# A change to a kernel

A Trainium2 kernel in raw Bass. Each change is traced through the code before it is run; then its result is given, and at the end why.

## The inputs

From the reference program:

~~~python
kernel_name = 'mk_adaln_d1_jaxref_r4_9dfe2f'
~~~

The reference program's inputs, by name, type and shape:

~~~text
L0_attn_x: float32 [4, 512, 512]
L0_attn_wq_down: float32 [512, 192]
L0_attn_wq_up: float32 [192, 2048]
L0_attn_wq_rope: float32 [192, 1024]
L0_attn_wkv_down: float32 [512, 128]
L0_attn_wk_up: float32 [128, 2048]
L0_attn_wv_up: float32 [128, 2048]
L0_attn_wk_rope: float32 [512, 64]
L0_attn_wo: float32 [2048, 512]
L0_ffn_router_w: float32 [16, 512]
L0_ffn_w_gate: float32 [16, 512, 352]
L0_ffn_w_up: float32 [16, 512, 352]
L0_ffn_w_down: float32 [16, 352, 512]
L0_ffn_sh_gate: float32 [512, 1408]
L0_ffn_sh_up: float32 [512, 1408]
L0_ffn_sh_down: float32 [1408, 512]
L0_ffn_sh_gate_w: float32 [512, 1]
L0_c: float32 [4, 512]
L0_wmod: float32 [512, 3072]
~~~

## The kernel

This version passes the check below. Parts that the changes do not touch are left out, as marked.

~~~python
from contextlib import ExitStack
import concourse.bass as bass
from concourse import mybir
F32 = mybir.dt.float32
F32R = mybir.dt.float32r
BF16 = mybir.dt.bfloat16
U32 = mybir.dt.uint32
I32 = mybir.dt.int32
ALU = mybir.AluOpType
ACT = mybir.ActivationFunctionType
AX = mybir.AxisListType
P = 128
B, L, H = 4, 512, 512
NH, HD, RD = 16, 128, 64
QR, KVR = 192, 128
E, TOPK, IM, ISH = 16, 4, 352, 1408
N = B * L
KC = H // P
TT = L // P
NT = N // P
# ... lines 21 to 25 left out
HG = 4
NG = NH // HG
# ... lines 28 to 30 left out
RW = E + 1
TS = 256
TILES = N * TOPK // TS + E
CHUNKS = TILES * TS // P
IC = [(0, 128), (128, 128), (256, 96)]
NI = len(IC)
WIDTH = [max(256, (i + 1) * P) for i in range(TT)]
def r32(ap):
    return ap.bitcast(F32)
# ... lines 40 to 43 left out
def hold(eng, sem, value, passed):
    eng.wait_ge(sem, value)
    eng.sem_inc(passed, 1)
def setup_block(nc, t, d):
    with ExitStack() as ctx:
        def sb(name, shape, dt=F32):
            return ctx.enter_context(nc.sbuf_tensor(name, shape, dt))
        def sem(name):
            return ctx.enter_context(nc.semaphore(name))
# ... lines 53 to 72 left out
        ps = ctx.enter_context(nc.psum_tensor("ps_setup", [P, 8, 512], F32))
# ... lines 74 to 80 left out
        wo_loaded = [sem(f"wo_loaded{quarter}") for quarter in range(NG)]
# ... lines 82 to 110 left out
        def load_wo(sp, quarter):
            first = quarter * HG
            sp.dma_start(wo[:, first % (2 * HG):first % (2 * HG) + HG, :],
                         d["wo"].rearrange("(h p) n -> p h n", p=HD)[:, first:first + HG, :]).then_inc(
                wo_loaded[quarter], 16)
        @block.sync
        def _(sp):
# ... lines 118 to 127 left out
            for h in range(NH):
# ... lines 129 to 131 left out
                sp.dma_start(r32(d["head_w"][h]), r32(head_w[:, h % 2, :, :].rearrange("p s c -> p (s c)"))).then_inc(
# ... lines 133 to 136 left out
            for par in range(2):
                sp.wait_ge(head_stored[par], 16 * NH // 2)
# ... lines 139 to 157 left out
        def _(act):
# ... lines 159 to 171 left out
            for dst, src, at, width in pieces:
                act.dma_start(down_raw[:, :, dst:dst + width], src[:, :, at:at + width]).then_inc(down_loaded, 16)
            act.dma_start(rw_row[0:E, :], d["router_w"]).then_inc(router_loaded, 16)
            act.dma_start(rw_row[E:RW, :], d["sh_gate_w"].rearrange("n a -> a n")).then_inc(router_loaded, 16)
            for name in ("rope_q", "rope_kc", "rope_ks"):
                act.dma_start(t[name][:, :], d[name]).then_inc(tables_loaded, 16)
            for h in range(NH):
# ... lines 179 to 182 left out
                nc.scalar.activation(head_w[:, h % 2, 2, :], ps[:, M_PS[h % 2], P:2 * P], ACT.Copy).then_inc(m_hi, 1)
                act.wait_ge(o_mm, h + 1)
                nc.scalar.activation(t["wo_hi"][:, h, :], ps[:, O_PS[h % 2], :], ACT.Copy).then_inc(o_hi, 1)
# ... lines 186 to 193 left out
        def turn(pe, h):
            if h % (NH // 2) == 0:
                pe.wait_ge(up_loaded[h // (NH // 2)], 64)
            if h >= 2:
                pe.wait_ge(turned_copied, h - 1)
            cols = slice(h * HD, (h + 1) * HD)
            bank = T_PS[h % 2]
            ident = t["ident"]
            nc.tensor.transpose(ps[:, bank, 0:P], wq_up[:, cols], ident[:, :])
            nc.tensor.transpose(ps[:, bank, P:P + QX], wq_up1[:, cols], ident[0:QX, 0:QX])
            nc.tensor.transpose(ps[:, bank, P + QX:2 * P], wq_up1[:, cols], ident[0:QX, 0:QX])
            nc.tensor.transpose(ps[:, bank, 2 * P:3 * P], wk_up[:, cols], ident[:, :])
            nc.tensor.transpose(ps[:, bank, 3 * P:4 * P], wv_up[:, cols], ident[:, :]).then_inc(turned, 1)
        @block.tensor
        def _(pe):
# ... lines 209 to 215 left out
            for h in range(NH):
# ... lines 217 to 226 left out
                if h % HG == 0:
                    pe.wait_ge(wo_loaded[h // HG], 16)
# ... lines 229 to 253 left out
        def split_products(dve, h):
            dve.wait_ge(m_hi, h + 1)
            nc.vector.tensor_tensor(head_w[:, h % 2, 1, :], ps[:, M_PS[h % 2], 0:P], r32(head_w[:, h % 2, 0, :]),
                                    ALU.subtract).then_inc(m_lo, 1)
            nc.vector.tensor_tensor(head_w[QX:P, h % 2, 2, :], ps[QX:P, M_PS[h % 2], P:2 * P],
                                    r32(head_w[QX:P, h % 2, 2, :]), ALU.subtract).then_inc(m_lo, 1)
            dve.wait_ge(rope_hi, h + 1)
            for half in range(2):
                out = slice(half * RD, (half + 1) * RD)
                nc.vector.tensor_tensor(head_w[QX:P, h % 2, 5, out], wqr1[QX:P, h * RD:(h + 1) * RD],
                                        r32(head_w[QX:P, h % 2, 5, out]), ALU.subtract).then_inc(rope1_lo, 1)
            dve.wait_ge(o_hi, h + 1)
            nc.vector.tensor_tensor(t["wo_lo"][:, h, :], ps[:, O_PS[h % 2], :], r32(t["wo_hi"][:, h, :]),
                                    ALU.subtract).then_inc(o_lo, 1)
        def take_mod(dve, j):
# ... lines 269 to 281 left out
            nc.vector.scalar_tensor_tensor(gate_abs[:, :], gate_row[:, :], -1.0, gate_row[:, :],
                                           ALU.mult, ALU.max).then_inc(gate_step, 1)
            nc.vector.tensor_scalar(gate_sgn[:, :], gate_row[:, :], 0.0, 2.0, ALU.is_ge,
                                    ALU.mult).then_inc(gate_step, 1)
# ... lines 286 to 288 left out
            nc.vector.scalar_tensor_tensor(mod_rows[:, half, :], gate_sgn[:, :], -1.0, gate_abs[:, :],
                                           ALU.add, ALU.mult).then_inc(gates_ready, 1)
        @block.vector
        def _(dve):
# ... lines 293 to 296 left out
            nc.vector.reciprocal(c_silu[:, :], c_silu[:, :]).then_inc(c_step, 1)
            dve.wait_ge(c_step, 2)
            nc.vector.tensor_tensor(c_silu[:, :], c_row[:, :], c_silu[:, :], ALU.mult).then_inc(c_step, 1)
# ... lines 300 to 305 left out
            for h in range(NH):
# ... lines 307 to 314 left out
                if h == NMOD + 1:
                    dve.wait_ge(router_mm, 1)
                    nc.vector.tensor_copy(t["router_T"][:, :, :].rearrange("p k e -> p (k e)"),
                                          ps[:, R_PS, 0:KC * RW]).then_inc(router_ready, 1)
# ... lines 319 to 322 left out
                if 2 <= h <= KC + 1:
                    dve.wait_ge(down_hi, h - 1)
                    nc.vector.tensor_tensor(t["down_lo"][:, h - 2, :], down_raw[:, h - 2, :],
                                            r32(t["down_hi"][:, h - 2, :]), ALU.subtract).then_inc(down_lo, 1)
            split_products(dve, NH - 1)
def attention_block(nc, t, d):
    with ExitStack() as ctx:
        def sb(name, shape, dt=F32):
            return ctx.enter_context(nc.sbuf_tensor(name, shape, dt))
        def sem(name):
# ... lines 333 to 347 stand in the diff
        q0_lo = sb("q0_lo", [P, L], F32R)
        q1_hi2 = sb("q1_hi2", [P, L], F32R)
        q1_lo = sb("q1_lo", [QX, L], F32R)
        kv_hi = sb("kv_hi", [P, L], F32R)
        kv_lo = sb("kv_lo", [P, L], F32R)
        kr_hi = sb("kr_hi", [P, L], F32R)
        kr_lo = sb("kr_lo", [P, L], F32R)
# ... lines 355 to 358 left out
        mod2 = r32(qc_hi[:, :, :])
        qc_lo = sb("qc_lo", [P, 2, L], F32R)
        qr_full = sb("qr_full", [P, L])
        qr_hi = sb("qr_hi", [P, 2, L], F32R)
        qr_lo = sb("qr_lo", [P, 2, L], F32R)
        mx = sb("mx", [P, 2, TT])
        nmx = sb("nmx", [P, 2, TT])
        sums = sb("sums", [P, 2, TT])
# ... lines 367 to 372 stand in the diff
        PROJ = [0, 1, 6, 7, 2]
        x_loaded = sem("x_loaded")
        ga_loaded = sem("ga_loaded")
        head_loaded = [sem(f"head_loaded{par}") for par in range(2)]
        x1_stored = sem("x1_stored")
        h2_stored = sem("h2_stored")
        mod_loaded = sem("mod_loaded")
        scaled_ready = sem("scaled_ready")
        rows_ready = sem("rows_ready")
        stats_ready = sem("stats_ready")
        mv_ready = sem("mv_ready")
# ... lines 384 to 390 stand in the diff
        h_hi_ready = sem("h_hi_ready")
        h_lo_ready = sem("h_lo_ready")
        proj_mm = sem("proj_mm")
        lat_hi = sem("lat_hi")
        lat_lo = sem("lat_lo")
        kv_full_ready = sem("kv_full_ready")
        kr_parts = sem("kr_parts")
# ... lines 398 to 400 left out
        zeros_ready = sem("zeros_ready")
        passed = {name: sem(f"passed_{name}") for name in ("sp", "pool", "dve", "act")}
        qr_mm = sem("qr_mm")
        qc_mm = sem("qc_mm")
        qr_full_ready = sem("qr_full_ready")
        qr_hi_ready = sem("qr_hi_ready")
        qr_lo_ready = sem("qr_lo_ready")
        qc_hi_ready = sem("qc_hi_ready")
        qc_lo_ready = sem("qc_lo_ready")
# ... lines 410 to 412 left out
        exp_done = sem("exp_done")
# ... lines 414 to 417 left out
        pt_lo_ready = sem("pt_lo_ready")
        ctx_mm = sem("ctx_mm")
        ctx_hi_ready = sem("ctx_hi_ready")
        ctx_lo_ready = sem("ctx_lo_ready")
        out_mm = sem("out_mm")
        gated_ready = sem("gated_ready")
# ... lines 424 to 430 stand in the diff
                for semaphore in seeded:
                    pool.sem_inc(semaphore, 1)
        def after(eng, semaphore, n):
            eng.wait_ge(semaphore, n + 1)
        block = ctx.enter_context(nc.Block())
        def steps(eng, b, step):
            step(b, 0, 0, first=True)
            with eng.Fori(0, NG - 1) as g:
# ... lines 439 to 445 stand in the diff
        def _(sp):
            def batch(b, last=False):
                hold(sp, gated_ready, 1 + b * (NG * TT), passed["sp"])
                sp.dma_start(ga_b[:, :], d["mod_rows"][bass.ds(b, 1), 0, :].to_broadcast([P, H])).then_inc(ga_loaded, 16)
                for h in range(2):
                    hold(sp, qc_mm, 1 + at_head(b, 0), passed["sp"])
                    sp.dma_start(r32(head_w[:, h, :, :].rearrange("p s c -> p (s c)")),
                                 r32(d["head_w"][h])).then_inc(head_loaded[h], 16)
                hold(sp, x1_stored, 1 + b * 16, passed["sp"])
                sp.dma_start(xt[:, :, :], d["x"][bass.ds(b, 1)].rearrange("a (t p) n -> p (a t) n", p=P)).then_inc(
                    x_loaded, 16)
                with sp.Fori(1, NH // 2) as pair:
                    for h in range(2):
                        hold(sp, qc_mm, 1 + at_head(b, pair * 2 + (h - 1)), passed["sp"])
# ... lines 460 to 469 stand in the diff
                                 ).then_inc(mod_loaded, 16)
                hold(sp, x_added, b * (NG * TT) + NG * TT, passed["sp"])
                sp.dma_start(d["x1"][bass.ds(b, 1)].rearrange("a (t p) n -> p (a t) n", p=P),
# ... lines 473 to 480 stand in the diff
            sp.dma_start(xn[:, :, :], d["x"][0].rearrange("(t p) n -> p t n", p=P)).then_inc(xn_loaded, 16)
            with sp.Fori(0, B - 1) as b:
# ... lines 483 to 504 stand in the diff
                    for tile in range(TT):
                        done = at_head(b, k) - HG + tile
# ... lines 507 to 539 stand in the diff
            def probs_high(b, k, i):
                done = at_head(b, k) * TT
                act.wait_ge(probs_T, done + (i + 1))
                if i == 0:
                    after(act, ctx_mm, at_head(b, k))
                nc.scalar.activation(pt_hi[:, 0:i + 1, i * P:(i + 1) * P],
                                     ps[:, PT, 0:(i + 1) * P].rearrange("p (k q) -> p k q", q=P),
                                     ACT.Copy).then_inc(pt_hi_ready, 1)
            def exps(b, k, par, i):
                act.wait_ge(nmx_ready, at_head(b, k) * TT + (i + 1))
# ... lines 550 to 556 stand in the diff
                    if not first:
                        probs_high(b, k - 1, i)
                    if not tail:
                        exps(b, k, j % 2, i)
                if not first:
                    after(act, ctx_mm, at_head(b, k))
# ... lines 563 to 572 stand in the diff
                act.wait_ge(v_T, b + 1)
# ... lines 574 to 592 stand in the diff
            def queries(b, k, par):
                n = at_head(b, k)
                pe.wait_ge(head_loaded[par], n * 8 + (16 - 8 * par))
                for bank, slot, mm, free in ((QRP, 3, qr_mm, qr_full_ready), (QC, 0, qc_mm, qc_lo_ready)):
# ... lines 597 to 603 left out
            def score(b, k, par, i, first):
                n = at_head(b, k)
                if i == 0:
                    after(pe, qc_lo_ready, n + 1)
                    after(pe, qr_lo_ready, n + 1)
                after(pe, exp_done, n * TT if first else n * TT + (i + 1 - TT))
# ... lines 610 to 626 left out
            def context(b, k):
# ... lines 628 to 632 left out
                for c in range(1, TT):
                    first_q = min(c, TT - 2) * P
                    three(nc, ps[:, CT, first_q:], v_hi[:, c, :], v_lo[:, c, :], pt_hi[:, c, first_q:],
                          pt_lo[:, c, first_q:], False, False)
                nc.tensor.matmul(ps[:, CT, :], v_lo[:, 0, :], pt_hi[:, 0, :], start=False,
                                 stop=True).then_inc(ctx_mm, 1)
            def project_out(b, k):
                n = at_head(b, k)
                after(pe, ctx_lo_ready, n)
                for tile in range(TT):
                    bank = PT + tile % 2
                    if tile >= 2:
                        after(pe, gated_ready, n - HG + (tile - 1))
                    for j in range(HG):
                        q = slice(tile * P, (tile + 1) * P)
                        head = bass.ds(k + (j - HG), 1) if not isinstance(k, int) else slice(k + j - HG, k + j - HG + 1)
                        w_hi, w_lo = (t[w][:, head, :].rearrange("p a n -> p (a n)") for w in ("wo_hi", "wo_lo"))
                        nc.tensor.matmul(ps[:, bank, :], ctx_hi[:, j, q], w_hi, start=(j == 0), stop=False)
                        nc.tensor.matmul(ps[:, bank, :], ctx_hi[:, j, q], w_lo, start=False, stop=False)
# ... lines 652 to 658 stand in the diff
                    if not first:
                        turn_probs(b, k - 1, (j - 1) % 2, i, after_out=(j == 1 and i == 0))
                    if not tail:
                        score(b, k, j % 2, i, first)
                if not first:
# ... lines 664 to 674 stand in the diff
                    cols = slice(m * P, (m + 1) * P)
                    for c in range(KC):
                        last = three(nc, ps[:, bank, :], t["down_hi"][:, c, cols], t["down_lo"][:, c, cols],
                                     h_hi[:, c, :], h_lo[:, c, :], c == 0, c == KC - 1)
# ... lines 679 to 742 stand in the diff
                n = at_head(b, k)
                dve.wait_ge(qr_mm, n + 1)
                after(dve, qr_lo_ready, n)
                nc.vector.tensor_tensor(qr_full[:, :], ps[:, QRP, :], t["rope_q"][:, :], ALU.mult).then_inc(
                    qr_full_ready, 1)
                after(dve, qr_full_ready, n + 1)
                nc.vector.tensor_copy(qr_hi[:, par, :], qr_full[:, :]).then_inc(qr_hi_ready, 1)
                dve.wait_ge(qc_hi_ready, n + 1)
                low(qc_lo[:, par, :], ps[:, QC, :], qc_hi[:, par, :], qc_lo_ready)
            def probs_low(b, k, i):
                dve.wait_ge(pt_hi_ready, at_head(b, k) * TT + (i + 1))
                out = (slice(None), slice(0, i + 1), slice(i * P, (i + 1) * P))
                low(pt_lo[out], ps[:, PT, 0:(i + 1) * P].rearrange("p (k q) -> p k q", q=P), pt_hi[out],
                    pt_lo_ready)
            def maxima(b, k, par, i):
                done = at_head(b, k) * TT
                dve.wait_ge(scores_mm, done + (i + 1))
                nc.vector.reduce_max(mx[:, par, i:i + 1], ps[:, S0 + i, 0:(i + 1) * P], AX.X).then_inc(mx_ready, 1)
                dve.wait_ge(mx_ready, done + (i + 1))
                nc.vector.tensor_scalar(nmx[:, par, i:i + 1], mx[:, par, i:i + 1], -SCALE, None,
                                        ALU.mult).then_inc(nmx_ready, 1)
            def normalize(b, k, par, i):
                done = at_head(b, k) * TT
                after(dve, exp_done, done + (i + 1))
                nc.vector.reciprocal(rsum[:, par, i:i + 1], sums[:, par, i:i + 1]).then_inc(rsum_ready, 1)
# ... lines 768 to 774 stand in the diff
                    if not first:
                        probs_low(b, k - 1, i)
                    if not tail:
                        maxima(b, k, j % 2, i)
                        if i > 0:
# ... lines 780 to 788 stand in the diff
                        after(dve, out_mm, done + 1)
                        if tile >= 2:
                            dve.wait_ge(x_added, done - 1)
                        nc.vector.tensor_tensor(gated[:, tile % 2, :], ps[:, PT + tile % 2, :], ga_b[:, :],
# ... lines 793 to 820 stand in the diff
                dve.wait_ge(ga_loaded, b * 16 + 16)
# ... lines 822 to 828 stand in the diff
            return outer.enter_context(nc.sbuf_tensor(name, shape, dt))
        t = {"logits": sb("logits", [P, NT, RW])}
        with ExitStack() as attn:
            def sa(name, shape, dt=F32):
                t[name] = attn.enter_context(nc.sbuf_tensor(name, shape, dt))
            sa("ident", [P, P])
            sa("eps", [P, 1])
# ... lines 836 to 838 left out
            sa("rope_kc", [P, L])
            sa("rope_ks", [P, L])
            sa("mod", [P, B, 2 * KC])
            sa("router_T", [P, KC, RW])
# ... lines 843 to 857 left out
        "before": np.tile(np.tril(np.ones((E, E), np.float32), -1).reshape(1, -1), (P, 1)),
# ... lines 859 to 869 left out
def route_block(nc, t, d):
    with ExitStack() as ctx:
        def sb(name, shape, dt=F32):
            return ctx.enter_context(nc.sbuf_tensor(name, shape, dt))
        def sem(name):
            return ctx.enter_context(nc.semaphore(name))
        expert_ids = sb("expert_ids", [P, E])
        before = sb("before", [P, E, E])
# ... lines 878 to 883 left out
        probs = sb("router_probs", [P, NT, E])
# ... lines 885 to 903 left out
        ps = ctx.enter_context(nc.psum_tensor("ps_route", [P, 2, 512], F32))
# ... lines 905 to 929 left out
        def _(act):
# ... lines 931 to 933 left out
            nc.scalar.activation(probs[:, :, :], probs[:, :, :], ACT.Exp).then_inc(exp_ready, 1)
# ... lines 935 to 942 left out
        def _(dve):
            done = [0]
            def step(ins):
                done[0] += 1
                ins.then_inc(step_done, 1)
                dve.wait_ge(step_done, done[0])
# ... lines 949 to 952 left out
            nc.vector.tensor_tensor(probs[:, :, :], logits, wide(top_logit[:, :]), ALU.subtract).then_inc(
# ... lines 954 to 976 left out
            nc.vector.tensor_tensor(member[:, :, :], member[:, :, :], chosen[:, 3, :, :], ALU.add).then_inc(
# ... lines 978 to 1012 left out
def shared_block(nc, t, d):
    with ExitStack() as ctx:
        def sb(name, shape, dt=F32):
            return ctx.enter_context(nc.sbuf_tensor(name, shape, dt))
        def sem(name):
            return ctx.enter_context(nc.semaphore(name))
        acc = t["acc"]
        h_hi = sb("h2_hi", [P, KC, N], F32R)
        h_lo = sb("h2_lo", [P, KC, N], F32R)
# ... lines 1022 to 1031 left out
        ps = ctx.enter_context(nc.psum_tensor("ps_shared", [P, 8, 512], F32))
# ... lines 1033 to 1047 left out
        def _(sp):
# ... lines 1049 to 1054 left out
            for part, name in ((h_hi, "h2_hi"), (h_lo, "h2_lo")):
                for b in range(B):
                    cols = slice(b * L, (b + 1) * L)
                    sp.dma_start(r32(part[:, :, cols]), r32(d[name][:, :, cols].rearrange("c p n -> p c n"))).then_inc(
# ... lines 1059 to 1062 left out
        def _(pool):
# ... lines 1064 to 1068 left out
            for s in range(NS):
# ... lines 1070 to 1076 left out
                nc.gpsimd.tensor_tensor(dn_lo[:, par, :, :], dn_raw[:, :, :], r32(dn_hi[:, par, :, :]),
                                        ALU.subtract).then_inc(w_lo_ready, 1)
                for tb in range(B):
                    for i, (_, rows) in enumerate(IC):
                        m = (s * B + tb) * NI + i
                        pool.wait_ge(act_hi_ready, m + 1)
                        nc.gpsimd.tensor_tensor(act_lo[0:rows, i, :], act_full[0:rows, m % 2, :],
                                                r32(act_hi[0:rows, i, :]), ALU.subtract).then_inc(act_lo_ready, 1)
# ... lines 1085 to 1088 left out
        def _(act):
            for m in range(NS * B * NI):
                i, (_, rows) = m % NI, IC[m % NI]
                act.wait_ge(up_mm, m + 1)
                nc.scalar.activation(silu[0:rows, m % 2, :], ps[0:rows, 2 * (m % 2), :], ACT.Silu).then_inc(
# ... lines 1094 to 1097 left out
                nc.scalar.activation(act_hi[0:rows, i, :], act_full[0:rows, m % 2, :], ACT.Copy).then_inc(
# ... lines 1099 to 1129 left out
        def _(dve):
            for s in range(NS):
# ... lines 1132 to 1139 left out
                for tb in range(B):
                    for i, (_, rows) in enumerate(IC):
# ... lines 1142 to 1145 left out
                        nc.vector.tensor_tensor(act_full[0:rows, m % 2, :], silu[0:rows, m % 2, :],
                                                ps[0:rows, 2 * (m % 2) + 1, :], ALU.mult).then_inc(act_full_ready, 1)
                    for i in range(TT):
                        tile = tb * TT + i
                        done = s * B * TT + tile
                        dve.wait_ge(down_mm, done + 1)
                        weight = t["shared_weight"][:, tile:tile + 1]
                        if s == 0:
                            nc.vector.tensor_scalar(acc[:, tile, :], ps[:, Y + i, :], weight, None,
                                                    ALU.mult).then_inc(y_added, 1)
                        else:
                            dve.wait_ge(y_added, done - B * TT + 1)
                            nc.vector.scalar_tensor_tensor(acc[:, tile, :], ps[:, Y + i, :], weight, acc[:, tile, :],
                                                           ALU.mult, ALU.add).then_inc(y_added, 1)
def routed_block(nc, t, d):
    with ExitStack() as ctx:
        def sb(name, shape, dt=F32):
            return ctx.enter_context(nc.sbuf_tensor(name, shape, dt))
        def sem(name):
            return ctx.enter_context(nc.semaphore(name))
# ... lines 1166 to 1171 left out
        h_hi = sb("h_tile_hi", [P, KC, TS], F32R)
        h_lo = sb("h_tile_lo", [P, KC, TS], F32R)
# ... lines 1174 to 1184 left out
        ps = ctx.enter_context(nc.psum_tensor("ps_routed", [P, 8, 512], F32))
# ... lines 1186 to 1197 left out
        h_hi_ready = sem("h_tile_hi_ready")
        h_lo_ready = sem("h_tile_lo_ready")
# ... lines 1200 to 1206 left out
        passed = {name: sem(f"passed2_{name}") for name in ("sp", "pool")}
        seeded = (gu_lo_ready, dn_lo_ready, turned, h_lo_ready, act_full_ready, act_lo_ready, down_mm,
                  y_ready, *y_stored)
        with nc.Block() as seeds:
            @seeds.gpsimd
            def _(pool):
                for semaphore in seeded:
                    pool.sem_inc(semaphore, 2)
        def after(eng, semaphore, n):
            eng.wait_ge(semaphore, n + 2)
        block = ctx.enter_context(nc.Block())
        def tiles(eng, body):
# ... lines 1219 to 1240 left out
        def _(pool):
            def gather(j, par):
# ... lines 1243 to 1248 left out
                for s in range(S):
                    nc.gpsimd.indirect_dma_start(
                        rows_in[:, par, s, :], None, d["h2_rows"],
                        bass.IndirectOffsetOnAxis(ap=index[:, par, 2 * s:2 * s + 1], axis=0)).then_inc(gathered[par], 16)
            def gu_low(j, par, c):
                pool.wait_ge(gu_hi_ready, j * KC + (c + 1))
                ins = nc.gpsimd.tensor_tensor(gu_lo[:, par, c, :], gu_raw[:, par, c, :], r32(gu_hi[:, par, c, :]),
# ... lines 1256 to 1258 left out
            def act_low(j, i):
                rows = IC[i][1]
# ... lines 1261 to 1311 left out
        def _(pe):
            def turn(j, par):
                pe.wait_ge(gathered[par], of_parity(j, par, 16 * S))
                after(pe, h_lo_ready, (j - 1) * 2 + 2)
                for c in range(KC):
                    for s in range(S):
                        at = (c % 2) * TS + s * P
                        last = nc.tensor.transpose(ps[:, T + c // 2, at:at + P],
                                                   rows_in[:, par, s, c * P:(c + 1) * P], ident[:, :])
                last.then_inc(turned, 1)
# ... lines 1322 to 1347 left out
        def _(dve):
# ... lines 1349 to 1357 left out
            def h_low(j):
                for half in range(2):
                    dve.wait_ge(h_hi_ready, j * 2 + (half + 1))
                    out = (slice(None), slice(2 * half, 2 * half + 2))
                    nc.vector.tensor_tensor(h_lo[out].rearrange("p c n -> p (c n)"), ps[:, T + half, :],
                                            r32(h_hi[out].rearrange("p c n -> p (c n)")),
                                            ALU.subtract).then_inc(h_lo_ready, 1)
            def activate(j, i):
                rows = IC[i][1]
# ... lines 1367 to 1394 left out
def combine_block(nc, t, d):
    with ExitStack() as ctx:
        def sb(name, shape, dt=F32):
            return ctx.enter_context(nc.sbuf_tensor(name, shape, dt))
        def sem(name):
            return ctx.enter_context(nc.semaphore(name))
# ... lines 1401 to 1410 left out
        def tokens(ap, b):
# ... lines 1412 to 1449 left out
        def sb(name, shape, dt=F32):
            t[name] = ctx.enter_context(nc.sbuf_tensor(name, shape, dt))
# ... lines 1452 to 1477 left out
def expert_layout(inputs):
    import numpy as np
    part = {k: np.asarray(inputs[f"L0_ffn_{k}"]) for k in ("w_gate", "w_up", "w_down", "sh_gate", "sh_up", "sh_down")}
# ... lines 1481 to 1503 left out
~~~

## The check

Each version is built for the chip and then run in the instruction-level simulator with its race detector on. The run must end, and the outputs must be finite and agree with the reference within bounds. A version can fail by a data race, a semaphore race, a deadlock, NaN or inf, wrong values, a read of memory that it has not written, or a refusal by the build. The simulator fills memory that was never written with NaN and refuses most reads of bytes that still belong to an earlier tile.

## Change 1, to the kernel above

~~~diff
--- before.py
+++ after.py
@@ -333,15 +333,16 @@
             return ctx.enter_context(nc.semaphore(name))
         xt = sb("xt", [P, TT, H])
         probs = sb("probs", [P, 2, TT, L])
-        normed, full = probs[:, 1, :, :], probs[:, 0, :, :]
+        full1 = rows = probs[:, 1, :, :]
+        full2 = probs[:, 0, :, :]
         xn = sb("xn", [P, TT, H])
         ctx_hi = sb("ctx_hi", [P, HG, L], F32R)
         ctx_lo = sb("ctx_lo", [P, HG, L], F32R)
-        h_hi, h_lo = ctx_hi, ctx_lo
+        h2_hi, h2_lo = ctx_hi, ctx_lo
         stats = sb("stats", [P, TT, 6])
-        mv = sb("mv", [P, TT, 2])
-        std = sb("std", [P, TT])
-        rstd = sb("rstd", [P, TT])
+        mv = sb("mv", [P, 2, TT, 2])
+        std = sb("std", [P, 2, TT])
+        rstd = sb("rstd", [P, 2, TT])
         mod_b = sb("mod_b", [P, 2 * KC])
         ga_b = sb("ga_b", [P, H])
         q0_hi = sb("q0_hi", [P, L], F32R)
@@ -367,6 +368,7 @@
         rsum = sb("rsum", [P, 2, TT])
         pt_hi = sb("pt_hi", [P, TT, L], F32R)
         pt_lo = sb("pt_lo", [P, TT, L], F32R)
+        h_hi, h_lo = pt_hi, pt_lo
         gated = sb("gated", [P, 2, H])
         ps = ctx.enter_context(nc.psum_tensor("ps_attn", [P, 8, 512], F32))
         QC, QRP, S0, PT, CT = 0, 1, 2, 6, 7
@@ -384,7 +386,8 @@
         xn_loaded = sem("xn_loaded")
         std_ready = sem("std_ready")
         rstd_ready = sem("rstd_ready")
-        normed_ready = sem("normed_ready")
+        xn_ready = sem("xn_ready")
+        rows_stored = sem("rows_stored")
         normed_T = sem("normed_T")
         mod_ready = sem("mod_ready")
         full_ready = sem("full_ready")
@@ -424,7 +427,7 @@
         x_added = sem("x_added")
         logits_mm = sem("logits_mm")
         logits_ready = sem("logits_ready")
-        seeded = (x1_stored, gated_ready, qc_mm, h2_stored, qr_full_ready, qc_lo_ready, exp_done, pt_lo_ready, ctx_lo_ready, logits_ready, logits_mm, h_lo_ready, qr_lo_ready, ctx_mm, out_mm)
+        seeded = (x1_stored, gated_ready, qc_mm, h2_stored, rows_stored, qr_full_ready, qc_lo_ready, exp_done, pt_lo_ready, ctx_lo_ready, logits_ready, logits_mm, h_lo_ready, qr_lo_ready, ctx_mm, out_mm)
         with nc.Block() as seeds:
             @seeds.gpsimd
             def _(pool):
@@ -439,7 +442,7 @@
                 for j in range(1, HG + 1):
                     step(b, g * HG + j, j)
             for j in range(1, HG + 1):
-                step(b, (NG - 1) * HG + j, j, last=(j >= HG - 1), tail=(j == HG))
+                step(b, (NG - 1) * HG + j, j, last=(j >= HG - 1), tail=(j == HG), ending=True)
         def at_head(b, k):
             return b * NH + k
         @block.sync
@@ -460,10 +463,9 @@
                         sp.dma_start(r32(head_w[:, h, :, :].rearrange("p s c -> p (s c)")),
                                      r32(d["head_w"][bass.ds(pair * 2 + h, 1)].rearrange("a p s -> (a p) s"))
                                      ).then_inc(head_loaded[h], 16)
-                if not last:
-                    hold(sp, normed_T, b * (2 * KC) + KC, passed["sp"])
-                    sp.dma_start(xn[:, :, :], d["x"][bass.ds(b + 1, 1)].rearrange("a (t p) n -> p (a t) n", p=P)
-                                 ).then_inc(xn_loaded, 16)
+                hold(sp, normed_T, b * (2 * KC) + KC, passed["sp"])
+                sp.dma_start(xn[:, :, :], d["x"][bass.ds(0 if last else b + 1, 1)].rearrange(
+                    "a (t p) n -> p (a t) n", p=P)).then_inc(xn_loaded, 16)
                 hold(sp, scores_mm, b * (NH * TT) + NH * TT, passed["sp"])
                 for row in range(2):
                     sp.dma_start(mod2[:, row, :], d["mod_rows"][bass.ds(b, 1), 2 + row, :].to_broadcast([P, H])
@@ -473,8 +475,8 @@
                              xt[:, :, :]).then_inc(x1_stored, 16)
                 hold(sp, rows_ready, b * TT + TT, passed["sp"])
                 sp.dma_start(d["h2_rows"][bass.ds(b * L, L)].rearrange("(t p) n -> p t n", p=P),
-                             normed[:, :, :]).then_inc(h2_stored, 16)
-                for part, ready, name in ((h_hi, h_hi_ready, "h2_hi"), (h_lo, h_lo_ready, "h2_lo")):
+                             rows).then_inc(rows_stored, 16)
+                for part, ready, name in ((h2_hi, h_hi_ready, "h2_hi"), (h2_lo, h_lo_ready, "h2_lo")):
                     hold(sp, ready, (ready is h_lo_ready) + b * (2 * KC) + 2 * KC, passed["sp"])
                     sp.dma_start(r32(d[name][:, :, bass.ds(b * L, L)].rearrange("c p n -> p c n")),
                                  r32(part[:, :, :])).then_inc(h2_stored, 16)
@@ -483,22 +485,26 @@
                 batch(b)
             batch(B - 1, last=True)
             after(sp, x1_stored, 16 * B)
-            after(sp, h2_stored, 48 * B)
+            after(sp, rows_stored, 16 * B)
+            after(sp, h2_stored, 32 * B)
         @block.gpsimd
         def _(pool):
-            nc.gpsimd.memset(r32(pt_hi[:, TT - 1, (TT - 2) * P:(TT - 1) * P]), 0.0).then_inc(zeros_ready, 1)
-            nc.gpsimd.memset(r32(pt_lo[:, TT - 1, (TT - 2) * P:(TT - 1) * P]), 0.0).then_inc(zeros_ready, 1)
-            def h_lows(r):
+            def normalize_xn(done):
+                hold(pool, rstd_ready, done, passed["pool"])
+                for i in range(TT):
+                    nc.gpsimd.tensor_scalar(xn[:, i, :], xn[:, i, :], mv[:, 0, i, 0:1], rstd[:, 0, i:i + 1],
+                                            ALU.subtract, ALU.mult).then_inc(xn_ready, 1)
+            def h_lows(r, lo, full, hi):
                 for c in range(1, KC, 2):
                     pool.wait_ge(h_hi_ready, r * KC + (c + 1))
-                    nc.gpsimd.tensor_tensor(h_lo[:, c, :], full[:, c, :], r32(h_hi[:, c, :]),
+                    nc.gpsimd.tensor_tensor(lo[:, c, :], full[:, c, :], r32(hi[:, c, :]),
                                             ALU.subtract).then_inc(h_lo_ready, 1)
             def rope_low(b, k, par):
                 n = at_head(b, k)
                 pool.wait_ge(qr_hi_ready, n + 1)
                 nc.gpsimd.tensor_tensor(qr_lo[:, par, :], qr_full[:, :], r32(qr_hi[:, par, :]),
                                         ALU.subtract).then_inc(qr_lo_ready, 1)
-            def step(b, k, j, first=False, last=False, tail=False):
+            def step(b, k, j, first=False, last=False, tail=False, ending=False):
                 if not last:
                     rope_low(b, k + 1, (j + 1) % 2)
                 if j == HG and not tail:
@@ -507,33 +513,31 @@
                         after(pool, gated_ready, done + 1)
                         nc.gpsimd.tensor_tensor(xt[:, tile, :], xt[:, tile, :], gated[:, tile % 2, :],
                                                 ALU.add).then_inc(x_added, 1)
+            normalize_xn(1)
             with pool.Fori(0, B) as b:
-                after(pool, h2_stored, b * 48)
-                h_lows(b * 2)
+                h_lows(b * 2, h_lo, full1, h_hi)
                 pool.wait_ge(kr_parts, b * 2 + 2)
-                nc.gpsimd.tensor_tensor(full[:, 3, :], full[:, 1, :], full[:, 2, :], ALU.add).then_inc(
+                nc.gpsimd.tensor_tensor(full1[:, 3, :], full1[:, 1, :], full1[:, 2, :], ALU.add).then_inc(
                     kr_full_ready, 1)
                 pool.wait_ge(lat_hi, b * 5 + 5)
-                nc.gpsimd.tensor_tensor(kr_lo[:, :], full[:, 3, :], r32(kr_hi[:, :]), ALU.subtract).then_inc(
+                nc.gpsimd.tensor_tensor(kr_lo[:, :], full1[:, 3, :], r32(kr_hi[:, :]), ALU.subtract).then_inc(
                     kr_lo_ready, 1)
+                for part in (pt_hi, pt_lo):
+                    nc.gpsimd.memset(r32(part[:, TT - 1, (TT - 2) * P:(TT - 1) * P]), 0.0).then_inc(zeros_ready, 1)
                 rope_low(b, 0, 0)
                 steps(pool, b, step)
-                for i in range(TT):
-                    pool.wait_ge(scaled_ready, b * TT + (i + 1))
-                    nc.gpsimd.tensor_tensor(normed[:, i, :], normed[:, i, :], mod2[:, 0, :], ALU.add).then_inc(
-                        rows_ready, 1)
-                h_lows(b * 2 + 1)
+                normalize_xn(b * (1 + TT) + 2)
+                h_lows(b * 2 + 1, h2_lo, full2, h2_hi)
         @block.scalar
         def _(act):
-            def deviations(r):
-                for i in range(TT):
-                    act.wait_ge(mv_ready, r * TT + (i + 1))
-                    nc.scalar.activation(std[:, i:i + 1], mv[:, i, 1:2], ACT.Sqrt, bias=t["eps"][:, :]).then_inc(
-                        std_ready, 1)
-            def h_highs(r):
+            def deviation(norm, tiles, done):
+                act.wait_ge(mv_ready, done)
+                nc.scalar.activation(std[:, norm, tiles], mv[:, norm, tiles, 1], ACT.Sqrt, bias=t["eps"][:, :]
+                                     ).then_inc(std_ready, 1)
+            def h_highs(r, hi, full):
                 for c in range(KC):
                     act.wait_ge(full_ready, r * KC + (c + 1))
-                    nc.scalar.activation(h_hi[:, c, :], full[:, c, :], ACT.Copy).then_inc(h_hi_ready, 1)
+                    nc.scalar.activation(hi[:, c, :], full[:, c, :], ACT.Copy).then_inc(h_hi_ready, 1)
             def query_high(b, k, par):
                 after(act, qc_mm, at_head(b, k) + 1)
                 nc.scalar.activation(qc_hi[:, par, :], ps[:, QC, :], ACT.Copy).then_inc(qc_hi_ready, 1)
@@ -550,7 +554,7 @@
                 nc.scalar.activation(probs[:, par, i, 0:(i + 1) * P], ps[:, S0 + i, 0:(i + 1) * P], ACT.Exp,
                                      bias=nmx[:, par, i:i + 1], scale=SCALE,
                                      accum_out=sums[:, par, i:i + 1]).then_inc(exp_done, 1)
-            def step(b, k, j, first=False, last=False, tail=False):
+            def step(b, k, j, first=False, last=False, tail=False, ending=False):
                 for i in range(TT):
                     if i == TT - 1 and not last:
                         query_high(b, k + 1, (j + 1) % 2)
@@ -563,10 +567,9 @@
                     if j == 1:
                         after(act, out_mm, at_head(b, k) - 1)
                     nc.scalar.activation(ctx_hi[:, j - 1, :], ps[:, CT, :], ACT.Copy).then_inc(ctx_hi_ready, 1)
+            deviation(0, slice(0, TT), TT)
             with act.Fori(0, B) as b:
-                deviations(b * 2)
-                after(act, h2_stored, b * 48)
-                h_highs(b * 2)
+                h_highs(b * 2, h_hi, full1)
                 for m, (out, bank) in enumerate(((q0_hi[:, :], 0), (q1_hi2[:, :], 1), (kv_hi[:, :], 6))):
                     act.wait_ge(proj_mm, b * 5 + (m + 1))
                     nc.scalar.activation(out, ps[:, bank, :], ACT.Copy).then_inc(lat_hi, 1)
@@ -574,19 +577,22 @@
                 nc.scalar.activation(v_hi[:, :, :].rearrange("p t c -> p (t c)"), ps[:, 3, :], ACT.Copy).then_inc(
                     lat_hi, 1)
                 act.wait_ge(kr_full_ready, b + 1)
-                nc.scalar.activation(kr_hi[:, :], full[:, 3, :], ACT.Copy).then_inc(lat_hi, 1)
+                nc.scalar.activation(kr_hi[:, :], full1[:, 3, :], ACT.Copy).then_inc(lat_hi, 1)
                 query_high(b, 0, 0)
+                after(act, h2_stored, b * 32)
                 steps(act, b, step)
-                deviations(b * 2 + 1)
-                h_highs(b * 2 + 1)
+                deviation(0, slice(0, TT), b * (2 * TT) + 2 * TT)
+                for i in range(TT):
+                    deviation(1, slice(i, i + 1), b * (2 * TT) + 2 * TT + (i + 1))
+                h_highs(b * 2 + 1, h2_hi, full2)
                 hold(act, logits_mm, 1 + b + 1, passed["act"])
                 nc.scalar.activation(t["logits"][:, bass.ds(b * TT, TT), :].rearrange("p t e -> p (t e)"),
                                      ps[:, PT, 0:TT * RW], ACT.Copy).then_inc(logits_ready, 1)
         @block.tensor
         def _(pe):
-            def turn(rows, i):
+            def turn(tokens, i):
                 for c in range(KC):
-                    ins = nc.tensor.transpose(ps[:, S0 + c, i * P:(i + 1) * P], rows[:, i, c * P:(c + 1) * P],
+                    ins = nc.tensor.transpose(ps[:, S0 + c, i * P:(i + 1) * P], tokens[:, i, c * P:(c + 1) * P],
                                               t["ident"][:, :])
                     if i == TT - 1:
                         ins.then_inc(normed_T, 1)
@@ -652,7 +658,7 @@
                         last = nc.tensor.matmul(ps[:, bank, :], ctx_lo[:, j, q], w_hi, start=False,
                                                 stop=(j == HG - 1))
                     last.then_inc(out_mm, 1)
-            def step(b, k, j, first=False, last=False, tail=False):
+            def step(b, k, j, first=False, last=False, tail=False, ending=False):
                 for i in range(TT):
                     if i == TT - 1 and not last:
                         queries(b, k + 1, (j + 1) % 2)
@@ -664,11 +670,10 @@
                     context(b, k - 1)
                 if j == HG:
                     project_out(b, k)
-            pe.wait_ge(zeros_ready, 2)
+            for i in range(TT):
+                pe.wait_ge(xn_ready, i + 1)
+                turn(xn, i)
             with pe.Fori(0, B) as b:
-                for i in range(TT):
-                    pe.wait_ge(normed_ready, b * (2 * TT) + (i + 1))
-                    turn(xn, i)
                 after(pe, h_lo_ready, b * (2 * KC) + KC)
                 after(pe, logits_ready, b)
                 for m, bank in enumerate(PROJ):
@@ -679,64 +684,73 @@
                     last.then_inc(proj_mm, 1)
                 pe.wait_ge(kv_full_ready, b + 1)
                 for i in range(TT):
-                    last = nc.tensor.transpose(ps[:, 3, i * P:(i + 1) * P], full[:, 0, i * P:(i + 1) * P],
+                    last = nc.tensor.transpose(ps[:, 3, i * P:(i + 1) * P], full1[:, 0, i * P:(i + 1) * P],
                                                t["ident"][:, :])
                 last.then_inc(v_T, 1)
                 pe.wait_ge(lat_lo, b * 4 + 2)
                 queries(b, 0, 0)
                 pe.wait_ge(lat_lo, b * 4 + 4)
                 pe.wait_ge(kr_lo_ready, b + 1)
+                pe.wait_ge(zeros_ready, b * 2 + 2)
                 steps(pe, b, step)
                 for i in range(TT):
                     pe.wait_ge(rows_ready, b * TT + (i + 1))
-                    turn(normed, i)
+                    turn(rows, i)
                 pe.wait_ge(full_ready, b * (2 * KC) + 2 * KC)
+                for i in range(TT):
+                    pe.wait_ge(xn_ready, b * TT + (TT + i + 1))
+                    turn(xn, i)
                 after(pe, gated_ready, b * (NG * TT) + NG * TT)
                 for i in range(TT):
                     for c in range(KC):
-                        last = nc.tensor.matmul(ps[:, PT, i * RW:(i + 1) * RW], full[:, c, i * P:(i + 1) * P],
+                        last = nc.tensor.matmul(ps[:, PT, i * RW:(i + 1) * RW], full2[:, c, i * P:(i + 1) * P],
                                                 t["router_T"][:, c, :], start=(c == 0), stop=(c == KC - 1))
                 last.then_inc(logits_mm, 1)
         @block.vector
         def _(dve):
-            def statistics(src, n, i):
+            def statistics(src, norm, i, n):
                 nc.vector.bn_stats(stats[:, i, :], src[:, i, :]).then_inc(stats_ready, 1)
                 hold(dve, stats_ready, n + (i + 1), passed["dve"])
-                nc.vector.bn_aggr(mv[:, i, :], stats[:, i, :]).then_inc(mv_ready, 1)
-            def normalize_rows(out, src, n, i):
-                dve.wait_ge(std_ready, n + (i + 1))
-                nc.vector.reciprocal(rstd[:, i:i + 1], std[:, i:i + 1]).then_inc(rstd_ready, 1)
-                dve.wait_ge(rstd_ready, n + (i + 1))
-                nc.vector.tensor_scalar(out[:, i, :], src[:, i, :], mv[:, i, 0:1], rstd[:, i:i + 1],
-                                        ALU.subtract, ALU.mult).then_inc(normed_ready, 1)
-            def h_low(r, c):
+                nc.vector.bn_aggr(mv[:, norm, i, :], stats[:, i, :]).then_inc(mv_ready, 1)
+            def inverse(norm, tiles, done):
+                dve.wait_ge(std_ready, done)
+                nc.vector.reciprocal(rstd[:, norm, tiles], std[:, norm, tiles]).then_inc(rstd_ready, 1)
+            def h_low(r, c, lo, full, hi):
                 dve.wait_ge(h_hi_ready, r * KC + (c + 1))
-                nc.vector.tensor_tensor(h_lo[:, c, :], full[:, c, :], r32(h_hi[:, c, :]), ALU.subtract).then_inc(
+                nc.vector.tensor_tensor(lo[:, c, :], full[:, c, :], r32(hi[:, c, :]), ALU.subtract).then_inc(
                     h_lo_ready, 1)
-            def take_turned(r, second):
-                after(dve, h_lo_ready, r * KC)
+            def take_first(b):
                 for c in range(KC):
-                    dve.wait_ge(normed_T, r * KC + (c + 1))
-                    if second:
-                        nc.vector.tensor_copy(full[:, c, :], ps[:, S0 + c, :]).then_inc(full_ready, 1)
-                    else:
-                        nc.vector.tensor_scalar(full[:, c, :], ps[:, S0 + c, :], mod_b[:, KC + c:KC + c + 1],
-                                                mod_b[:, c:c + 1], ALU.mult, ALU.add).then_inc(full_ready, 1)
+                    dve.wait_ge(normed_T, b * (2 * KC) + (c + 1))
+                    nc.vector.tensor_scalar(full1[:, c, :], ps[:, S0 + c, :], mod_b[:, KC + c:KC + c + 1],
+                                            mod_b[:, c:c + 1], ALU.mult, ALU.add).then_inc(full_ready, 1)
                     if c % 2 == 1:
-                        h_low(r, c - 1)
+                        h_low(b * 2, c - 1, h_lo, full1, h_hi)
+            def take_second(b):
+                for c in range(KC):
+                    dve.wait_ge(normed_T, b * (2 * KC) + (KC + c + 1))
+                    nc.vector.tensor_copy(full2[:, c, :], ps[:, S0 + c, :]).then_inc(full_ready, 1)
+                    if c % 2 == 1:
+                        h_low(b * 2 + 1, c - 1, h2_lo, full2, h2_hi)
             def finish_rows(b, tile):
-                n, done = (b * 2 + 1) * TT, (b * NH + NH) - HG + tile
+                at = b * (2 * TT) + 2 * TT
+                done = (b * NH + NH) - HG + tile
                 after(dve, gated_ready, done + 1)
                 nc.vector.tensor_tensor(xt[:, tile, :], xt[:, tile, :], gated[:, tile % 2, :], ALU.add).then_inc(
                     x_added, 1)
                 dve.wait_ge(x_added, done + 1)
-                statistics(xt, n, tile)
-                normalize_rows(normed, xt, n, tile)
+                statistics(xt, 1, tile, at)
+                dve.wait_ge(mv_ready, at + (tile + 1))
                 if tile == 0:
                     dve.wait_ge(mod_loaded, b * 32 + 32)
-                dve.wait_ge(normed_ready, n + (tile + 1))
-                nc.vector.tensor_tensor(normed[:, tile, :], normed[:, tile, :], mod2[:, 1, :], ALU.mult).then_inc(
-                    scaled_ready, 1)
+                nc.vector.scalar_tensor_tensor(rows[:, tile, :], xt[:, tile, :], mv[:, 1, tile, 0:1], mod2[:, 1, :],
+                                               ALU.subtract, ALU.mult).then_inc(scaled_ready, 1)
+                done = b * (1 + TT) + (2 + tile + 1)
+                inverse(1, slice(tile, tile + 1), done)
+                dve.wait_ge(rstd_ready, done)
+                dve.wait_ge(scaled_ready, b * TT + (tile + 1))
+                nc.vector.scalar_tensor_tensor(rows[:, tile, :], rows[:, tile, :], rstd[:, 1, tile:tile + 1],
+                                               mod2[:, 0, :], ALU.mult, ALU.add).then_inc(rows_ready, 1)
             def low(out, bank, hi, ready):
                 nc.vector.tensor_tensor(out, bank, r32(hi), ALU.subtract).then_inc(ready, 1)
             def query_rope(b, k, par):
@@ -768,7 +782,7 @@
                 dve.wait_ge(rsum_ready, done + (i + 1))
                 nc.vector.tensor_scalar(probs[:, par, i, 0:(i + 1) * P], probs[:, par, i, 0:(i + 1) * P],
                                         rsum[:, par, i:i + 1], None, ALU.mult).then_inc(probs_ready, 1)
-            def step(b, k, j, first=False, last=False, tail=False):
+            def step(b, k, j, first=False, last=False, tail=False, ending=False):
                 for i in range(TT):
                     if i == TT - 1 and not last:
                         query_rope(b, k + 1, (j + 1) % 2)
@@ -780,9 +794,16 @@
                             normalize(b, k, j % 2, i - 1)
                 if not tail:
                     normalize(b, k, j % 2, TT - 1)
+                if ending and not tail and j >= HG - 2:
+                    if j == HG - 2:
+                        dve.wait_ge(xn_loaded, b * 16 + 32)
+                    for i in range((j - HG + 2) * TT // 2, (j - HG + 3) * TT // 2):
+                        statistics(xn, 0, i, b * (2 * TT) + TT)
                 if not first:
                     dve.wait_ge(ctx_hi_ready, at_head(b, k))
                     low(ctx_lo[:, j - 1, :], ps[:, CT, :], ctx_hi[:, j - 1, :], ctx_lo_ready)
+                if tail:
+                    inverse(0, slice(0, TT), b * (1 + TT) + 2)
                 if j == HG:
                     for tile in range(TT):
                         done = at_head(b, k) - HG + tile
@@ -793,28 +814,26 @@
                                                 ALU.mult).then_inc(gated_ready, 1)
                         if tail:
                             finish_rows(b, tile)
+            dve.wait_ge(xn_loaded, 16)
+            for i in range(TT):
+                statistics(xn, 0, i, 0)
+            inverse(0, slice(0, TT), 1)
             with dve.Fori(0, B) as b:
                 nc.vector.tensor_copy(mod_b[:, :], t["mod"][:, bass.ds(b, 1), :].rearrange("p a k -> p (a k)")
                                       ).then_inc(mod_ready, 1)
                 dve.wait_ge(mod_ready, b + 1)
-                dve.wait_ge(xn_loaded, b * 16 + 16)
-                for i in range(TT):
-                    statistics(xn, b * (2 * TT), i)
-                for i in range(TT):
-                    normalize_rows(xn, xn, b * (2 * TT), i)
-                after(dve, logits_mm, b)
-                after(dve, h2_stored, b * 48)
-                take_turned(b * 2, False)
+                after(dve, rows_stored, b * 16)
+                take_first(b)
                 dve.wait_ge(lat_hi, b * 5 + 1)
                 low(q0_lo[:, :], ps[:, 0, :], q0_hi[:, :], lat_lo)
                 dve.wait_ge(lat_hi, b * 5 + 2)
                 low(q1_lo[:, :], ps[0:QX, 1, :], q1_hi2[0:QX, :], lat_lo)
                 dve.wait_ge(lat_hi, b * 5 + 3)
-                nc.vector.tensor_copy(full[:, 0, :], ps[:, 6, :]).then_inc(kv_full_ready, 1)
+                nc.vector.tensor_copy(full1[:, 0, :], ps[:, 6, :]).then_inc(kv_full_ready, 1)
                 low(kv_lo[:, :], ps[:, 6, :], kv_hi[:, :], lat_lo)
                 dve.wait_ge(proj_mm, b * 5 + 5)
-                nc.vector.tensor_tensor(full[:, 1, :], ps[:, 7, :], t["rope_kc"][:, :], ALU.mult).then_inc(kr_parts, 1)
-                nc.vector.tensor_tensor(full[:, 2, :], ps[:, 2, :], t["rope_ks"][:, :], ALU.mult).then_inc(kr_parts, 1)
+                nc.vector.tensor_tensor(full1[:, 1, :], ps[:, 7, :], t["rope_kc"][:, :], ALU.mult).then_inc(kr_parts, 1)
+                nc.vector.tensor_tensor(full1[:, 2, :], ps[:, 2, :], t["rope_ks"][:, :], ALU.mult).then_inc(kr_parts, 1)
                 dve.wait_ge(lat_hi, b * 5 + 4)
                 low(v_lo[:, :, :].rearrange("p t c -> p (t c)"), ps[:, 3, :], v_hi[:, :, :].rearrange("p t c -> p (t c)"),
                     lat_lo)
@@ -822,7 +841,7 @@
                 dve.wait_ge(x_loaded, b * 16 + 16)
                 query_rope(b, 0, 0)
                 steps(dve, b, step)
-                take_turned(b * 2 + 1, True)
+                take_second(b)
 def block_kernel(nc, d):
     with ExitStack() as outer:
         def sb(name, shape, dt=F32):
~~~

### Trace

1. The diff in order.
- Names: `normed`/`full` become `full1 = rows` (probs slot 1) and `full2` (probs slot 0). `h2_hi/h2_lo` alias ctx_hi/ctx_lo; `h_hi/h_lo` alias pt_hi/pt_lo. mv, std, rstd gain a norm axis.
- Semaphores: `normed_ready` out; `xn_ready`, `rows_stored` in, the latter seeded.
- sp: xn reloaded after every batch (batch 0 again at the end); rows stored on `rows_stored`.
- pool: normalizes xn, memsets zeros per batch, no longer adds mod2.
- act: one `deviation` over all tiles, then four single ones.
- pe: next batch's xn turned at the end of the batch.
- dve: statistics of xn inside the last steps, `inverse`, new `finish_rows`.

2. Do counts of `mv_ready` agree? Prologue gives 4. Batch b: xn statistics with n = b*8+4 (8 after batch 0), then xt with at = b*8+8 (12). Act waits `deviation(0,..., b*8+8)`, then b*8+8+(i+1). `stats_ready` runs alike: n+(i+1). Order on dve: steps j=2 (tiles 0,1) and j=3 (tiles 2,3), then the tail's finish_rows. Consistent.

3. `std_ready`: prologue 1; batch b adds 1+4, so the norm-0 one lands at b*5+2 and tile ones at b*5+2+tile+1. dve's `inverse(0,...,b*(1+TT)+2)` and `done = b*(1+TT)+(2+tile+1)` match. `rstd_ready`: prologue 1, batch b: 2+5b, then tiles. Pool holds at b*5+2. Increments all come from dve in order. Matches.

4. Does the tail's wait for std deadlock? dve in the tail (j=4) runs `inverse(0)` after ctx_lo, waiting for act's deviation, which follows act's `steps`. Act's tail step: probs_high(k-1,i) for i 0..3, then ctx_hi after ctx_mm. dve in the tail does probs_low, waits ctx_hi_ready, low. Act needs pt_lo and ctx_mm only through pe, which needs pt_lo from dve, issued earlier. After ctx_hi act reaches deviation, needing mv b*8+8, already issued at j=3. No cycle. Then dve enters the out_mm loop; pe project_out awaits ctx_lo. Fine. finish_rows(tile) awaits single deviations whose mv precedes them. Fine.

5. Does act stall on query/other work? `deviation(0)` at the end of steps has no outer dependence. Closed.

6. xn: sp waits `normed_T` at b*8+4, then loads; the prologue turn gives 4 increments, each on the i==TT-1 transposes, which complete in order, so all earlier transposes are done (the Trainium skill states TensorE matmuls complete in program order). In batch b the end turn of xn adds normed_T b*8+8+4 = (b+1)*8+4. Order: rows turn makes b*8+8, xn turn b*8+12. The take_second wait b*8+(4+c+1) gets rows; take_first at b+1 waits (b+1)*8+(c+1), xn's. Good. xn_loaded: initial 16, batch b 32+16b; dve waits b*16+32. One xn DMA in flight at a time: the next issue follows normed_T of the next batch, ordered after the load was consumed. Good.

7. Pool's normalize writes xn: needs rstd from dve, whose reciprocal follows bn_stats reads of xn; dve held stats_ready before bn_aggr, so reads completed before rstd. mv read on pool: bn_aggr to mv[:,0]; act waited mv_ready, then std, then rstd: chain transitive. The next write of mv[:,0] at the next batch follows normed_T via xn_loaded, thus after pool's reads. The xn DMA itself goes transitively through pe's xn_ready. pool tensor_scalar uses SBUF only. xn_ready: prologue 4, batch b adds 4: pe waits b*4+(4+i+1). Good.

8. Act's std[:,0] rewrite at batch b: prior reader dve reciprocal(0) → rstd → pool → xn turn → load → stats → mv_ready. Ordered. std[:,1,tile] likewise follows its reciprocal of the earlier batch through rstd wait on dve. rstd[:,1,tile] read by dve only. mv[:,1,tile] rewritten on dve after own reads: the read by `scalar_tensor_tensor` completed by the scaled_ready wait. act's read of mv[:,1] is ordered by std.

9. Banks S0..S0+3 (2..5). The xn turn at batch end writes banks 2-5 after `full_ready` b*8+8, that is, take_second's copies all done. The rows turn comes after steps: last exps of scores: rows_ready depends on much later dve work; exp_done precedes probs and context. Then take_first of batch b+1 reads banks 2-5, while pe's PROJ writes bank 2 last (index 4) after `h_lo_ready` b*8+4, seeded +1. h_lo_ready comes from pool and dve, both after full_ready of all c? Count 4 of batch b means all four lows, hence all h_hi, hence all full1. So bank 2's reader is finished. Bank 3 v transpose after kv_full_ready: dve later. Scores 2..5 after exp_done... first scores write banks 4,5: `after(exp_done, n*TT)` plus pe earlier waits; take_first done. Bank 2 rope_ks read and bank 3 v_lo read before the scores: lat_lo b*4+4 covers v_lo, kr_lo covers bank 2. Fine.

10. Pool's h_lows(b*2+1) vs act's logits: PT bank. `logits` matmul after gated_ready, as before. pe xn turn before it: waits xn_ready, pool: normalize_xn is before h_lows; pool not blocked by act. OK. act's logits hold then next batch h_highs(b*2+2) waits full_ready; dve's take_first needs rows_stored 16b and normed_T. rows_stored for batch b: sp order after x_added and x1 store; fine.

11. full1 = rows = probs slot 1. take_first(b+1) writes full1: readers are rows DMA (rows_stored, all 16(b+1)) and pe rows turn (normed_T later). Good. rows written in finish_rows: probs slot 1 previous users: head k%2=1; last head index 15: which parity? The step for head k uses j%2; head 15 in j=3, par 1; its turn_probs read precedes context, ctx_lo. Good; the tail's finish happens after out_mm. exps of par 1 by act done. full2 = slot 0: head 14, par 0, done earlier. full2 written by take_second; the removed `after(logits_mm)` guarded full. full2's next write is exps head 0 of b+1, par 0 (act), which is after act's `hold(logits_mm, 1+b+1)` in program order. Good. pool h_lows reads full2 (c odd): act's exps in b+1 must follow: pe score needs... pool's rope_low(0,0) after h_lows in pool order, score awaits qr_lo; but same-engine completion: h_lo_ready b*8+8 awaited by pe at next batch `after(h_lo_ready,(b+1)*8+4)`. Covered. full1 slot 1's exps head 1 later than pool's kr_lo read, covered by pe kr_lo_ready wait.

12. h_hi/h_lo alias pt. h_highs(b*2) writes pt_hi in batch b+1: readers context of head 15: ctx_mm; act waited it. h_lo (dve, pool) writes pt_lo: full_ready and h_hi chain after act. Good. Zeros memset: pool writes pt[:,3,256:384], where h_hi[:,3,256:384] was read by pe's projections; order? Pool waits lat_hi b*5+5 before kr_lo; kr_hi follows kr_full, after kr_parts, after proj_mm b*5+5. So projections finished. dve's h_low(c=2), pool's own c=3 read of h_hi: pool reads then pe's h_lo wait, done. Writers of pt afterward: probs_high i=3 writes [:,0:4,384:512]; i=2 writes 0:3. So region disjoint, and others covered by later pe order. act's first probs_high write after probs_T. pe waits zeros_ready b*2+2. Two memsets per batch from pool; matches.

13. h2_hi = ctx_hi: act h_highs(b*2+1) writes ctx_hi after full_ready, after rows after out_mm of the last. Pool/dve h2_lo likewise. Next ctx_hi write at steps: act `after(h2_stored, b*32)`, before steps. ctx_lo by dve: follows ctx_hi_ready. h2_stored: two DMAs share it, 32 per batch; the wait is at full 32b+1. Intermediate values are not waited. Pool/dve reads of h2_hi: h_lo_ready covered; sp holds h_lo at 1+b*8+8. Good.

14. mod2 aliases qc_hi: sp's load after scores_mm of all. Rows use mod2 now in dve only; next qc_hi write by act query_high(b+1,0,0) after qc_mm, pe past lat_lo by dve, later than the rows ops. `mod2[:,1]` multiplies, then `mod2[:,0]` adds, as formerly. Math: (x-mean)*scale*rstd+shift. Same. mod2 in F32 view via r32; fine.

15. Semaphore-race question: `rstd_ready` is held by pool while dve continues with tile inverses: wait-ge at b*5+2, increments only from dve; pool late sees more, still legitimate since single incrementer in order. Is `hold` meant to bar a value passing? For `xn_loaded` the dve wait is direct: `dve.wait_ge(xn_loaded, b*16+32)`, and the next issue follows dve. `h_lo_ready` comes from dve and pool both: waits only at 4-multiples; can next round's increments meet an earlier wait? pe waits b*8+4; sp holds b*8+8. dve's second-round increments follow pe's progress. For sp's b*8+8: next-round h_low in b+1 by dve could run before pool's c=3 low of the current round? dve take_first(b+1) → h_low c=0 needs h_hi_ready (b+1)*8+1, act; act's h_highs(b+1) writes follow only the logits hold and full_ready. Pool's h_lows(b*2+1) could still be at c=1 or 3. sp holding at 1+b*8+8 would then be met by dve's two next-round increments in place of pool's. Previously `take_turned` opened with `after(dve, h_lo_ready, r*KC)`, which closed exactly this. The new take_first/take_second have no such wait.

16. Does another line close step 15? take_first(b+1) waits rows_stored (b+1)*16 and normed_T, both independent of pool's h_lows: normed_T needs xn_ready from pool's normalize_xn, which precedes h_lows in pool's program. logits_mm needs nothing from pool's h_lows. So after xn_ready dve can run take_first(b+1): full_ready, act's h_hi after logits, then h_low c=0, increment of h_lo_ready, while pool's tensor_tensor c=3 is outstanding. No edge orders them. Sp's hold(h_lo_ready, 1+b*8+8) can be met by different increments. Similarly, the first-round pair: pe's wait b*8+4 versus take_second increments is safe, as those follow pe. Also act's h_hi c of b+1 writes pt_hi, not h2, so data itself is separate.

17. Weighing: space, values, deadlock and data ordering close. The only open place is `h_lo_ready`, shared by dve and pool, with sp's wait for the second round unguarded against dve's next-round increments. The race detector should report such a wait as soon as the increments are unordered with it, on any schedule. The forecast is a semaphore race.

Verdict before the run: it fails with a semaphore race (chance of passing: 22 in 100).

### Result

The version failed with a semaphore race.

~~~text
SemaphoreRace: DVE (I-2953) increments semaphore 161:h_lo_ready from 9 to 10 and is not ordered after SP (I-1059)'s wait for it >= 9, which can be met by Pool (I-1249) (incremented it to 7), Pool (I-1253) (incremented it to 9) and also by Pool (I-1249) (incremented it to 7) and this update: on hardware the wait may pass after either.
~~~

## Trying a fix

Step 15 found it. With the seed, SP's wait for `h_lo_ready` >= 9 closes batch 0; Pool's c=1 and c=3 lows reach 7 and 9, and DVE's 9 to 10 is batch 1's first low. `take_first` needs that increment ordered after the full previous count, as `take_turned` did.

~~~diff
--- before.py
+++ after.py
@@ -721,4 +721,5 @@
                     h_lo_ready, 1)
             def take_first(b):
+                after(dve, h_lo_ready, b * (2 * KC))
                 for c in range(KC):
                     dve.wait_ge(normed_T, b * (2 * KC) + (c + 1))
~~~

DVE now waits for 1 + 8b before batch b's first low, so its increments follow all that SP counts; Pool's follow through `full_ready` and `h_hi_ready`. The seed meets batch 0's wait. No cycle opens: the awaited lows need only `take_second` and ACT work already issued. `take_second` comes after PE's first-round wait and needs no guard. A second fault, hidden because the run stopped at batch 0's end, remains the main risk. Chance of passing: 82 in 100.

The patched version passed the check.

The run confirms that the restored wait removes the reported race and that the check finds no second fault; the patched version was not run on a chip. It cures the fault; all four of `take_first`'s `full1` writes in batch b now also wait for Pool's last lows of the batch before. The forecast's "need only `take_second` and ACT work" is too narrow: Pool's `normalize_xn` precedes `h_lows` in its program, but its inputs come earlier, so no cycle opens.

## Why change 1 failed

For a wait for at least a count, an increment that the wait did not count is safe when it is ordered after that wait or after the increments it counted; the message applies this rule. Before the change, `after(dve, h_lo_ready, r * KC)` at the head of `take_turned` gave the second order. `after(dve, h2_stored, b * 48)` in the DVE loop, which the change also dropped, gave the first, since SP issues the store of `h2_lo` after its wait.

A chip could be harmed: SP's wait gates the DMA of `h2_lo`, which could store the c=3 slice before Pool writes it.

The trace in hindsight. The forecast before change 1's run was right. Step 15 decided it, and step 16 showed that no other line closes the gap. Step 13 had closed the same hold too early ("sp holds h_lo at 1+b*8+8. Good"), which step 15 overturns. In step 15, "dve's two next-round increments" fits the case where both of Pool's lows are outstanding; with c=3 alone outstanding, one suffices (8 to 9), as the message shows. Step 9's "first scores write banks 4,5" is false: `maxima` reads `S0 + i`, so the scores occupy banks 2 to 5; the body of `score` is left out. Step 16's "data itself is separate" overlooks that the early wait releases the `h2_lo` store.

To carry over. When a change drops waits and more than one engine increments a semaphore, check that each next-round increment is still ordered after every wait for this round's count, or else after the increments that such a wait counts.
